# A change to a kernel

A Trainium2 kernel in raw Bass. Each change is traced through the code before it is run; then its result is given, and at the end why.

## The inputs

From the reference program:

~~~python
kernel_name = 'mk_xattn_ffn_d2_seqx_r4_0f9454'
~~~

The reference program's inputs, by name, type and shape:

~~~text
x: float32 [1, 2048, 256]
ctx_1024: float32 [1, 1601, 256]
L0_xattn_Wq: float32 [256, 128]
L0_xattn_Wk: float32 [256, 128]
L0_xattn_Wv: float32 [256, 128]
L0_xattn_Wo: float32 [128, 256]
L0_xattn_bo: float32 [256]
L0_xattn_Wfc: float32 [256, 256]
L0_xattn_ln_gamma: float32 [256]
L0_xattn_ln_beta: float32 [256]
L0_ffn_router_w: float32 [8, 256]
L0_ffn_expert_bias: float32 [8]
L0_ffn_w1: float32 [8, 512, 256]
L0_ffn_w3: float32 [8, 512, 256]
L0_ffn_w2: float32 [8, 256, 512]
L0_ffn_sw1: float32 [2, 512, 256]
L0_ffn_sw3: float32 [2, 512, 256]
L0_ffn_sw2: float32 [2, 256, 512]
L1_xattn_Wq_c: float32 [256, 256]
L1_xattn_bq_c: float32 [256]
L1_xattn_Wk_s: float32 [256, 256]
L1_xattn_bk_s: float32 [256]
L1_xattn_Wv_s: float32 [256, 256]
L1_xattn_bv_s: float32 [256]
L1_xattn_Wq_s: float32 [256, 256]
L1_xattn_bq_s: float32 [256]
L1_xattn_Wk_c: float32 [256, 256]
L1_xattn_bk_c: float32 [256]
L1_xattn_Wv_c: float32 [256, 256]
L1_xattn_bv_c: float32 [256]
L1_xattn_Wg: float32 [256, 512]
L1_xattn_bg: float32 [256]
L1_ffn_gate_W: float32 [8, 256]
L1_ffn_expert_W: float32 [8, 256, 256]
L1_ffn_out_W: float32 [256, 256]
~~~

## The kernel

This version passes the check below. Parts that the changes do not touch are left out, as marked.

~~~python
import concourse.bass as bass
from concourse import mybir
from contextlib import ExitStack
F32 = mybir.dt.float32
F32R = mybir.dt.float32r
I32 = mybir.dt.int32
ALU = mybir.AluOpType
ACT = mybir.ActivationFunctionType
AX = mybir.AxisListType.X
ds = bass.ds
P = 128
D = 256
DC = D // P
S = 2048
NT = S // P
C = 1601
NC = -(-C // P)
# ... lines 18 to 33 left out
def build(nc, A, out):
    top = ExitStack()
    with top:
        def sb(ctx, name, shape, dt=F32):
            return ctx.enter_context(nc.sbuf_tensor(name, shape, dt))
        def split_pair(ctx, name, shape):
            return sb(ctx, name + "_hi", shape, F32R), sb(ctx, name + "_lo", shape, F32R)
        banks = [top.enter_context(nc.psum_tensor(f"bank{i}", [P, 512], F32)) for i in range(0, 4)]
# ... lines 42 to 59 left out
        def sems(ctx, names):
            got = [free_sems.pop(0) for _ in names.split()]
            def give_back(taken):
# ... lines 63 to 65 left out
                for first, last in zip(firsts, lasts):
                    nc.gpsimd.sem_clear(range(first, last + 1))
# ... lines 68 to 80 left out
        def request_shared(ctx, tag, e, raw):
            loaded = sems(ctx, f"{tag}ld1 {tag}ld3 {tag}ld2")
            for k, w in enumerate(("w1T", "w3T", "w2T")):
                waiting_loads.append((raw[:, k * DC * F:(k + 1) * DC * F].rearrange("p (c n) -> p c n", n=F if k < 2 else D),
                                      A[w][e], loaded[k]))
            return loaded
        def closing_expert(raw, w_hi, w_lo, XT_hi, XT_lo, w12, pos, rows_out, first_back, raw_loaded, fw_hi, fw_lo, kept_s):
            tag = "s1"
            NB, FC, TB = S // 512, F // P, 4
            with ExitStack() as ctx:
# ... lines 91 to 97 left out
                (routed_added, stat, inv, normal, turned, t_high, t_low, next_high, next_low, fold_done, fold_high, fold_low) = sems(
                    ctx, "routed_added s1stat s1inv s1normal s1turned s1t_high s1t_low next_high next_low s1fold_done s1fold_high "
                         "s1fold_low")
                wk, wq, wv, bk = fold_parts(fw_hi, fw_lo)
# ... lines 102 to 163 left out
                def _(act):
# ... lines 165 to 178 left out
                    def next_weight(k):
# ... lines 180 to 183 left out
                        act.activation((wk, wq, wv)[k][0][:, :, 0:D], raw_weight(k), ACT.Copy).then_inc(next_high, 1)
                    def folded_weight():
                        act.wait_ge(next_low, 3)
                        act.wait_ge(fold_done, 1)
# ... lines 188 to 214 left out
                def _(dve):
# ... lines 216 to 259 left out
                    def folded_weight():
# ... lines 261 to 265 left out
                        m.then_inc(fold_low, 1)
# ... lines 267 to 299 left out
                def _(pe):
# ... lines 301 to 320 left out
                    def turn(b, h):
# ... lines 322 to 324 left out
                        if b == NB - 2:
                            pe.wait_ge(fold_low, 1)
# ... lines 327 to 354 left out
        def experts(raw, w_hi, w_lo, XT_hi, XT_lo, Fx, LG, w12, pos, table):
# ... lines 356 to 392 left out
            with ExitStack() as outer:
# ... lines 394 to 436 left out
                with ExitStack() as ctx:
# ... lines 438 to 458 left out
                    posf, row, base = (sb(ctx, n, [P, 2 * NT]) for n in ("posf", "row", "base"))
# ... lines 460 to 484 left out
                    def one_hot(eng, k, i):
                        m = k * NT + i
                        eng.tensor_scalar(hot_r[k][:, i, :], lane, row[:, m:m + 1], None, ALU.is_equal).then_inc(hots[k], 1)
# ... lines 488 to 499 left out
                    def _(pool):
                        pool.iota(rank_i.rearrange("p (i e) -> p i e", e=E), pattern=[[0, NT], [-1, E]], base=E,
                                  channel_multiplier=0).then_inc(made, 1)
                        pool.iota(lim_i.rearrange("p (h e i) -> p h e i", h=2, e=E), pattern=[[-P, 2], [0, E], [RT, E]], base=P,
                                  channel_multiplier=0).then_inc(made, 1)
                        pool.iota(tl_i.rearrange("p (i e) -> p i e", e=E), pattern=[[1, NCH], [0, E]], base=0,
                                  channel_multiplier=0).then_inc(made, 1)
                        pool.iota(lane_i, pattern=[[1, P]], base=0, channel_multiplier=0).then_inc(made, 1)
                        pool.iota(chunk_i, pattern=[[P, NL]], base=0, channel_multiplier=0).then_inc(made, 1)
                        pool.iota(ids_i, pattern=[[P, NT]], base=0, channel_multiplier=1).then_inc(made, 1)
# ... lines 510 to 515 left out
                        pool.memset(te[:, NR:NR + 1], float(E + 1)).then_inc(known, 1)
                        pool.wait_ge(whole, 1)
                        pool.affine_select(out=below[:, :], in_=ones[:, :].bitcast(F32), compare_op=ALU.is_gt, fill=0.0,
                                           base=0, pattern=[[1, P]], channel_multiplier=-1).then_inc(known, 1)
# ... lines 520 to 553 left out
                    def _(dve):
# ... lines 555 to 573 left out
                        def link(ins):
                            links[0] += 1
                            ins.then_inc(ch, 1)
                            dve.wait_ge(ch, links[0])
# ... lines 578 to 619 left out
                        def places():
                            first = tiles_b[:, 0, 8:8 + E]
# ... lines 622 to 639 left out
                            dve.tensor_tensor(base[:, :], posf[:, :], row[:, :], ALU.subtract).then_inc(placed, 1)
# ... lines 641 to 766 left out
                with ExitStack() as ctx:
# ... lines 768 to 789 left out
                    def _(pool):
# ... lines 791 to 793 left out
                        for j in range(NR - 1):
                            n = len(chunks_of(j))
                            first = P * chunks_of(j)[0]
# ... lines 797 to 804 left out
                    def _(act):
                        def silu(g, c):
                            act.wait_ge(hd, g * FC + c + 1)
                            act.activation(sil[:, c % 2, :], banks[c % 2][:, 0:RT], ACT.Silu).then_inc(sd, 1)
# ... lines 809 to 946 left out
                    def _(pe):
# ... lines 948 to 1001 left out
                        def slot(kind, j, par, g, s, came, nth):
# ... lines 1003 to 1033 left out
                            if kind == LAST:
                                for c in range(1, FC):
                                    result(*own, c)
                                for which, split in enumerate((w0, w1)):
                                    pe.wait_ge(split, NR + 1)
                                    for k in range(DC):
                                        mm3(pe, banks[2 + which][:, :], up(w_hi, 1 - par, which, k, 0), up(w_lo, 1 - par, which, k, 0),
# ... lines 1041 to 1043 left out
        def first_attention(Q_hi, Q_lo, scale, K_hi, K_lo, V_hi, V_lo, wof, router, wfc, Fx, XT_hi, XT_lo, LG, on_sync,
                            raw, loads, w_hi, w_lo):
            nq, nk, nk_cols = NT, NC, C
# ... lines 1047 to 1050 left out
            with ExitStack() as ctx:
# ... lines 1052 to 1073 left out
                tb = [banks[0], banks[1]]
                ob, jb = banks[2], banks[3]
                featured, f_kept, w_high, w_low = sems(ctx, "featured f_kept w_high w_low")
                LAST = nq - 1
                def feature_bank(n):
                    return banks[n if n < 4 else 2 + n % 2]
# ... lines 1080 to 1087 left out
                def real(j):
                    return 0 <= j < nq
# ... lines 1090 to 1223 left out
                def _(act):
# ... lines 1225 to 1235 left out
                    def finish(i):
                        act.wait_ge(pv_done, i + 1)
                        act.activation(sum_lo[:, :], ob[:, P:2 * P], ACT.Copy).then_inc(f_act, 1)
# ... lines 1239 to 1257 left out
                    for i in range(nq):
# ... lines 1259 to 1272 left out
                        if real(i - 2):
                            finish(i - 2)
# ... lines 1275 to 1284 left out
                    finish(LAST - 1)
# ... lines 1286 to 1290 left out
                    finish(LAST)
# ... lines 1292 to 1343 left out
                def _(dve):
# ... lines 1345 to 1359 left out
                    def finish(i):
                        t = total[:, i:i + 1]
                        dve.wait_ge(exp_done, i + 1)
                        dve.tensor_tensor(t, rsum[:, 0, i:i + 1], rsum[:, 1, i:i + 1], ALU.add).then_inc(inv_done, 1)
                        dve.wait_ge(f_act, i + 1)
                        if i >= 2:
                            dve.wait_ge(cx_split, i - 1)
                        dve.tensor_tensor(cx[:, i % 2, :], ob[:, 0:P], sum_lo[:, :], ALU.add).then_inc(summed, 1)
                        dve.wait_ge(inv_done, 2 * i + 1)
                        dve.reciprocal(RI[:, i:i + 1], t).then_inc(inv_done, 1)
# ... lines 1370 to 1411 left out
                    for i in range(nq):
# ... lines 1413 to 1440 left out
                        if real(i - 2):
                            finish(i - 2)
# ... lines 1443 to 1459 left out
                    finish(LAST - 1)
# ... lines 1461 to 1469 left out
                    finish(LAST)
# ... lines 1471 to 1489 left out
        def first_row(i):
            return max(0, (2 * C * P * i + C - S) // (2 * S))
        def last_row(i):
            return min(C - 1, (2 * C * (P * i + P - 1) + C - S) // (2 * S) + 1)
# ... lines 1494 to 1497 left out
        def fold(pe, keys_w, queries_w, bias_col, m_bank, ready, need, done):
            (k_hi, k_lo), (q_hi, q_lo), (b_hi, b_lo) = keys_w, queries_w, bias_col
            pe.wait_ge(ready, need)
            for m in range(DC):
                x = slice(m * P, (m + 1) * P)
                for c in range(DC):
                    last = mm3(pe, m_bank[m][:, 0:D + 2], k_hi[:, c, x], k_lo[:, c, x], q_hi[:, c, :], q_lo[:, c, :],
                               c == 0, m == 1 and c == DC - 1)
            for m in range(DC):
                x = slice(m * P, (m + 1) * P)
                for c in range(DC):
                    mm3(pe, m_bank[0][:, D + 4 + 2 * m:D + 6 + 2 * m], q_hi[:, c, x], q_lo[:, c, x], b_hi[:, c, :], b_lo[:, c, :],
                        False, False)
            for c in range(DC):
                last = mm3(pe, m_bank[0][:, D + 8:D + 10], b_hi[:, c, 0:1].to_broadcast([P, P]), b_lo[:, c, 0:1].to_broadcast([P, P]),
                           q_hi[:, c, D:D + 2], q_lo[:, c, D:D + 2], False, c == DC - 1)
            last.then_inc(done, 1)
        def cross_phase(raw, raw_loaded, folded_dram, fw_hi, fw_lo, K_hi, K_lo, scores_f, kept_s, kept_c):
            kept = nc.dram_tensor("tokens_kept", (S, D), F32, kind="Internal").ap()
            scale = D ** -0.5
            NB = S // 512
            touching = [[r for r in range(NC) if first_row(i) < (r + 1) * P and last_row(i) >= r * P] for i in range(NT)]
            assert max(len(t) for t in touching) <= 2
            SG, CG = 6, 8
            GROUPS = [(2 * g, 2 if g < SG - 1 else 3) for g in range(SG)] + [(2 * q, 2) for q in range(CG)]
            NG = SG + CG
            TAIL = C - (NC - 1) * P + (C - (NC - 1) * P) % 2
            def in_cross(g):
                return g >= SG
            def chunk(g, t):
                return TAIL if g == SG - 1 and t == 2 else P
            def width(g):
                return sum(chunk(g, t) for t in range(GROUPS[g][1]))
            def per_block(g):
                return 1 if g == SG - 1 else 2
# ... lines 1533 to 1535 left out
            first = [sum(count[:g]) for g in range(NG + 1)]
            group_of = [g for g in range(NG) for _ in range(count[g])]
            NBLK = first[NG]
            NSB = first[SG]
            tiles_before = [sum(n for _, n in GROUPS[:g]) for g in range(NG + 1)]
            def keys_of(n):
                g = group_of[n]
                k = (n - first[g]) * per_block(g)
                return range(k, min(k + per_block(g), keys_in(g)))
            def closes(n):
                return n + 1 == first[group_of[n] + 1]
            def opens(n):
                return n == first[group_of[n]]
            LEAD = 13
            behind = [[] for _ in range(NBLK)]
            for m in range(first[1] + LEAD - first[1], first[SG - 1]):
                behind[m - LEAD].append(m)
            for b, at in enumerate([-5, -5, -4, -2, -2, -1, -1, 0, 0, 0, 1, 1, 1, 2, 2, 2]):
                behind[first[SG - 2] + at].append(first[SG - 1] + b)
            for b in range(7):
                behind[first[SG - 1] + 5 + b].append(first[SG] + b)
            for b, at in enumerate([-2, -1, 0, 1, 2, 2, 2]):
# ... lines 1558 to 1564 stand in the diff
            def spread_step(g):
                return -1 if g == 0 else max_step(g) + 1
            def open_from(g):
                return -1 if g == 0 else spread_step(g) + 1
            def reached(n, ahead):
                m = 0
# ... lines 1571 to 1577 stand in the diff
                V_hi = sb(ctx, "V1_hi", [P, NT * (D + 2)], F32R)
                V_lo = sb(ctx, "V1_lo", [P, NT * D], F32R)
                pt = sb(ctx, "pt", [P, 3, 2, 512], F32R)
                top = sb(ctx, "top", [P, 4])
# ... lines 1582 to 1585 left out
                row_i = sb(ctx, "row_i", [P, NC], I32)
                row_f = sb(ctx, "row_f", [P, NC])
# ... lines 1588 to 1592 left out
                wk, wq, wv, bk = fold_parts(fw_hi, fw_lo)
# ... lines 1594 to 1607 left out
                def tent(i):
                    return tents[i // 3 % 2][:, i % 3 * 2 * P:(i % 3 * 2 + 2) * P]
# ... lines 1610 to 1616 left out
                apart, apart_m, where = rows[:, 1664:1920], rows[:, 1920:2176], rows[:, 2176:2304]
                def row(r):
# ... lines 1619 to 1637 left out
                def place(n):
                    g = group_of[n]
                    b, w = n - first[g], width(g) * len(keys_of(n))
                    if g < SG - 1:
                        t, o = (scores_f, n % 14 * 512) if n % 14 < 8 else (raw, (n % 14 - 8) * 512)
                    elif g == SG - 1:
                        t, o = third_place(b)
                    else:
                        t, o = CROSS_PLACES[g - SG][b]
# ... lines 1647 to 1649 left out
                def place_free(n):
                    g = group_of[n]
                    b = n - first[g]
                    if g < SG - 1:
                        return n - 13
                    if g == SG - 1:
                        return (28, 28, 28, 32, 32, 32, 32, 32, 32, 33, 34, 34, 0, 0, 0, 0)[b]
                    c0, c1 = first[SG], first[SG + 1]
                    if g == SG:
                        return (45, 47, 48, 35, 36, 50, 51)[b]
                    if g == SG + 1:
                        return (52, c0 + 1, c0 + 2, c0 + 3, c0 + 4, 0, 52)[b]
                    if g == SG + 2:
                        return c0 + 6
                    if g == SG + 3:
                        return (c1 + 1, c1 + 2, c1 + 3, c1 + 4, c1 + 5, c1 + 5, c1 + 5)[b]
                    if g == SG + 4:
                        return c1 + 6 if b == 0 else first[SG + 2] + min(b, 5) + (2 if b == 6 else 0)
                    return first[g - 2] + b + 1
# ... lines 1669 to 1673 left out
                (fold_high, fold_low, fold_done, fold_kept_high, fold_kept_low, late_high, late_low) = sems(
                    ctx, "fold_high fold_low fold_done fold_kept_high fold_kept_low late_high late_low")
# ... lines 1676 to 1679 left out
                (row_known, tent_step, tent_done, rows_high, rows_split) = sems(
                    ctx, "row_known tent_step tent_done rows_high rows_split")
# ... lines 1682 to 1686 left out
                weighted_bank = [wide[:, 0:512], wide[:, 512:1024], banks[2]]
                mb = banks[3]
                turning = [wide[:, 1024:1536], wide[:, 1536:2048]]
                LAST = NT - 1
                def jb(i):
                    return score_bank[0] if i == LAST else banks[0]
                def xb(i):
                    return score_bank[1] if i == LAST else banks[1 + i % 2]
# ... lines 1695 to 1705 left out
                def unit_bank(u):
                    return banks[u % 3] if u < NU else banks[u % 2]
                def token_half(h):
                    return slice((3 * 4 + 2 * h) * P, (3 * 4 + 2 * h + 2) * P)
                def key_units_behind(n):
                    if n < first[SG - 2] + 5:
                        return range(0)
                    if n < first[SG - 1]:
                        return range(n - first[SG - 2] - 5, n - first[SG - 2] - 4)
                    b = n - first[SG - 1]
                    return range(3 + b, 4 + b) if b < 5 else range(0)
                def value_units_behind(n):
                    b = n - first[SG - 1]
# ... lines 1719 to 1722 left out
                def post(n):
                    g = group_of[n]
                    q, b = g - SG, n - first[g]
                    return (b, 2 * q - 2, 2 * q - 1) if q >= 0 else (-1, -9, -9)
                def real(i):
                    return 0 <= i < NT
                @blk.sync
                def _(sp):
# ... lines 1731 to 1735 left out
                    sp.wait_ge(low_done, first[SG - 1] + 3)
# ... lines 1737 to 1754 left out
                def _(pe):
                    pe.sem_inc(unit_done, 2)
                    def unit(u):
                        kind, b, h = UNITS[u]
                        if u >= 3:
                            pe.wait_ge(unit_low, u - 2)
                        bank = unit_bank(u)
                        if kind == "v":
                            x = slice(b * P, (b + 1) * P)
                            for c in range(DC):
                                m = mm3(pe, bank[:, 0:D + 2], XT_hi[:, c, x], XT_lo[:, c, x], wv[0][:, c, :], wv[1][:, c, :],
                                        c == 0, c == DC - 1)
                        else:
                            x, y = slice(b * 512, (b + 1) * 512), slice(h * P, (h + 1) * P)
                            for c in range(DC):
                                m = mm3(pe, bank[:, :], wk[0][:, c, y], wk[1][:, c, y], XT_hi[:, c, x], XT_lo[:, c, x],
                                        c == 0, c == DC - 1)
                        m.then_inc(unit_done, 1)
# ... lines 1773 to 1779 left out
                    def key_unit(j):
# ... lines 1781 to 1785 left out
                        for c in range(DC):
                            m = mm3(pe, unit_bank(u)[:, 0:n], wk[0][:, c, h * P:(h + 1) * P], wk[1][:, c, h * P:(h + 1) * P],
# ... lines 1788 to 1805 left out
                    def score(n):
                        g = group_of[n]
                        w, x = width(g), slice(GROUPS[g][0] * P, GROUPS[g][0] * P + width(g))
                        q_hi, q_lo = (XT_hi, XT_lo) if in_cross(g) else (CT_hi, CT_lo)
                        if n >= 2:
                            pe.wait_ge(evacuated, n - 1)
                        if in_cross(g):
                            pe.wait_ge(unit_low, NU + NKS if n >= NSB + 6 else NU + min(NKS, 2 + 2 * ((n - NSB) // 2)))
                        else:
                            pe.wait_ge(unit_low, 6 if n < 6 else 16)
                        for j, k in enumerate(keys_of(n)):
                            y = slice(k * P, (k + 1) * P)
                            for c in range(DC):
                                m = mm3(pe, score_bank[n % 2][:, j * w:(j + 1) * w], K_hi[:, c, y], K_lo[:, c, y], q_hi[:, c, x], q_lo[:, c, x],
                                        j == 0 and c == 0, k == keys_of(n)[-1] and c == DC - 1)
                        m.then_inc(scored, 1)
                    def max_turn(g):
                        pe.wait_ge(folded, g + 1)
                        if g:
                            pe.wait_ge(lowered, first[g])
                        for t in range(GROUPS[g][1]):
# ... lines 1827 to 1829 left out
                    def spread_turn(g):
                        pe.wait_ge(spread, g + 1)
                        for t in range(GROUPS[g][1]):
# ... lines 1833 to 1835 left out
                    def weighted(n):
                        g = group_of[n]
# ... lines 1838 to 1841 left out
                        elif g == SG:
                            pe.wait_ge(unit_low, NV + min(NC, keys_of(n)[-1] + 1))
                        hi, lo = pt[:, n % 3, 0, :], pt[:, n % 3, 1, :]
                        for t in range(GROUPS[g][1]):
                            if opens(n) and g:
                                pe.wait_ge(finished, tiles_before[g - 1] + min(t + 1, GROUPS[g - 1][1]))
                            dst = weighted_bank[t][0:chunk(g, t), :]
                            for j, k in enumerate(keys_of(n)):
# ... lines 1850 to 1852 left out
                                m = pe.matmul(dst[:, 0:D + 2], lo[:, x], v_hi(k), start=False, stop=closes(n) and k == keys_of(n)[-1])
                            if closes(n) and t + 1 < GROUPS[g][1]:
                                m.then_inc(summed, 1)
                        m.then_inc(weighted_done, 1)
                    def interpolate(i):
                        pe.wait_ge(tent_done, i + 1)
# ... lines 1859 to 1862 left out
                        elif i == LAST:
                            pe.wait_ge(evacuated, NBLK)
                        else:
                            pe.wait_ge(biased, i)
                        for n, r in enumerate(touching[i]):
                            t, x = tent(i)[:, n * P:(n + 1) * P], slice(r * P, (r + 1) * P)
# ... lines 1869 to 1912 left out
                    def closing_step(b, u, v):
# ... lines 1914 to 1931 left out
                        if b == 5 and real(u):
                            x_turn(u)
                        if b == 5 and real(u + 2):
# ... lines 1935 to 1959 stand in the diff
                        weighted(n)
                        for j in value_units_behind(n):
# ... lines 1962 to 1969 stand in the diff
                        for g in range(1, NG):
                            if max_step(g) == n:
                                max_turn(g)
# ... lines 1973 to 1990 left out
                def _(act):
                    def unit(u):
                        kind, b, h = UNITS[u]
                        act.wait_ge(unit_done, u + 1)
                        bank = unit_bank(u)
                        if kind == "k":
                            act.activation(K_hi[:, h, b * 512:(b + 1) * 512], bank[:, :], ACT.Identity,
                                           bias=kept_s[:, 2 * h:2 * h + 1]).then_inc(unit_high, 1)
                        else:
                            act.activation(v_hi(b)[:, 0:D], bank[:, 0:D], ACT.Copy).then_inc(unit_high, 1)
# ... lines 2001 to 2010 left out
                    def fold_weight(k):
                        act.wait_ge(raw_loaded[3 + k], 16)
                        src = two(raw[:, (3 + k) * 512:(4 + k) * 512])
                        if k == 0:
                            act.wait_ge(unit_done, 16)
                            m = act.activation(wk[0], src, ACT.Copy)
                        elif k == 1:
                            act.activation(bk[0], BKS.unsqueeze(2).to_broadcast([P, DC, 2]), ACT.Copy)
                            act.activation(wq[0][:, :, D:D + 2], BQC.unsqueeze(2).to_broadcast([P, DC, 2]), ACT.Copy)
                            m = act.activation(wq[0][:, :, 0:D], src, ACT.Copy)
                        else:
                            act.wait_ge(unit_done, NU)
                            m = act.activation(wv[0][:, :, 0:D], src, ACT.Copy)
                        m.then_inc(fold_high, 1)
                    def folded_weight():
                        act.wait_ge(fold_done, 1)
                        for c in range(DC):
                            act.activation(wk[0][:, c, :], banks[c][:, 0:D], ACT.Copy)
                            act.activation(wv[0][:, c, D:D + 2], banks[c][:, D:D + 2], ACT.Copy)
                        act.activation(kept_c[:, :], banks[0][:, D + 4:D + 10], ACT.Copy).then_inc(fold_kept_high, 1)
# ... lines 2031 to 2036 left out
                    def value_unit(i):
# ... lines 2038 to 2043 left out
                        act.wait_ge(weighted_done, first[SG - 1] + i + 1)
                        act.activation(v_hi(i)[:, 0:D], unit_bank(u)[:, 0:D], ACT.Copy).then_inc(unit_high, 1)
                    def evacuate(n):
                        g = group_of[n]
                        w = width(g)
                        act.wait_ge(scored, n + 1)
                        if place_free(n) > 0:
                            act.wait_ge(low_done, place_free(n))
                        if 11 <= n < 14:
                            act.wait_ge(fold_low, n - 10)
                        if g == SG - 1 and n == first[g] + 12:
                            act.wait_ge(x_kept, 16 * NB)
                        if n == first[SG + 1] + 5:
                            act.wait_ge(rows_split, 2)
                        if n < first[1]:
                            act.wait_ge(unit_low, 1 + max(UNITS.index(("v", k, 0)) for k in keys_of(n)))
                        if g == SG + 2:
                            act.wait_ge(rows_split, NC)
                        if g == SG:
                            act.wait_ge(unit_low, NV + sum(k not in EARLY for k in range(keys_of(n)[-1] + 1)))
                        for j, k in enumerate(keys_of(n)):
                            m = act.activation(place(n)[:, j * w:(j + 1) * w], score_bank[n % 2][:, j * w:(j + 1) * w], ACT.Identity,
                                               bias=(t_c if in_cross(g) else t_s)[:, k:k + 1])
                        m.then_inc(evacuated, 1)
                    def spread_max(g):
# ... lines 2069 to 2071 left out
                        for t in range(GROUPS[g][1]):
# ... lines 2073 to 2078 left out
                    def high(n):
# ... lines 2080 to 2083 left out
                        act.activation(pt[:, n % 3, 0, 0:width(group_of[n]) * len(keys_of(n))], src, ACT.Copy).then_inc(high_done, 1)
# ... lines 2085 to 2089 left out
                    def x_split(i):
                        act.wait_ge(x_turned, i + 1)
                        if i >= 2:
                            act.wait_ge(second_done, i - 1)
                        act.activation(xt(i)[0], two(xb(i)[:, 0:D]), ACT.Copy).then_inc(x_high, 1)
# ... lines 2095 to 2113 left out
                    def normalise(i):
                        act.wait_ge(inv, 3 * i + 3)
                        if i:
                            act.wait_ge(x_turned, i)
                        act.activation(xn, token(i), ACT.Identity, bias=SHIFT[:, i:i + 1],
# ... lines 2119 to 2157 stand in the diff
                        if b == 1 and real(u):
                            gate_high(u)
                        if b == 3 and real(v):
                            copy(v)
                        if b == 3 and real(v - 2):
                            x_split(v - 2)
                        if b == 4 and real(v - 2):
# ... lines 2165 to 2174 stand in the diff
                        if b == 2 and real(u):
                            squash(u)
                        if b == 4 and real(u):
# ... lines 2178 to 2193 left out
                    for n in range(NBLK):
                        b, u, v = post(n)
                        early_step(b, u, v)
# ... lines 2197 to 2206 left out
                        for m in behind[n]:
                            evacuate(m)
# ... lines 2209 to 2230 left out
                    x_split(LAST - 2)
# ... lines 2232 to 2236 left out
                    x_split(LAST - 1)
# ... lines 2238 to 2240 left out
                    x_split(LAST)
# ... lines 2242 to 2244 left out
                def _(pool):
                    four = slice(12, 16)
                    r, h = RSTD[:, four], SHIFT[:, four]
                    pool.iota(row_i[:, :], pattern=[[P, NC]], base=0, channel_multiplier=1).then_inc(row_known, 1)
                    pool.wait_ge(row_known, 1)
                    pool.tensor_copy(row_f[:, :], row_i[:, :]).then_inc(row_known, 1)
                    pool.wait_ge(row_known, 2)
                    pool.tensor_scalar(no_key[:, :], row_f[:, NC - 1:NC], C - 0.5, -1.0e30, ALU.is_gt, ALU.mult).then_inc(row_known, 1)
# ... lines 2253 to 2261 left out
                    def link(ins):
                        steps[0] += 1
                        ins.then_inc(tent_step, 1)
                        pool.wait_ge(tent_step, steps[0])
# ... lines 2266 to 2282 stand in the diff
                        if i >= 6:
                            pool.wait_ge(between, i - 5)
                        pool.tensor_scalar(tent(i)[:, 0:n * P], d, 0.0, None, ALU.max).then_inc(tent_done, 1)
                        pool.wait_ge(tent_done, i + 1)
                    def split_rows(k):
                        a, z = ROW_CHUNKS[k]
                        pool.wait_ge(rows_high, k + 1)
                        pool.tensor_tensor(of_rows(CT_lo, a, z), rows_of(a, z), of_rows(CT_hi, a, z).bitcast(F32),
                                           ALU.subtract).then_inc(rows_split, z - a)
# ... lines 2292 to 2299 left out
                    def inverse(i):
                        pool.wait_ge(stat, 2 * i + 2)
                        one = RSTD[:, i:i + 1]
                        pool.tensor_scalar(one, MV[:, 2 * i + 1:2 * i + 2], EPS, None, ALU.add).then_inc(inv, 1)
                        pool.wait_ge(inv, 3 * i + 1)
# ... lines 2305 to 2310 stand in the diff
                    tents_of(1)
                    for i in range(NT):
                        mix(i)
# ... lines 2314 to 2317 left out
                def _(dve):
                    def unit(u):
                        kind, b, h = UNITS[u]
                        bank = unit_bank(u)
                        dve.wait_ge(unit_high, u + 1)
                        if kind == "k":
                            s = slice(b * 512, (b + 1) * 512)
                            dve.scalar_tensor_tensor(out=K_lo[:, h, s], in0=bank[:, :], scalar=kept_s[:, 2 * h:2 * h + 1],
                                                     in1=K_hi[:, h, s].bitcast(F32), op0=ALU.add,
                                                     op1=ALU.subtract).then_inc(unit_low, 1)
                        else:
                            dve.tensor_tensor(v_lo(b), bank[:, 0:D], v_hi(b)[:, 0:D].bitcast(F32), ALU.subtract)
                            dve.tensor_scalar(t_s[:, b:b + 1], bank[:, D:D + 1], kept_s[:, 4:5], None, ALU.add).then_inc(unit_low, 1)
# ... lines 2331 to 2335 left out
                    def fold_weight(k):
                        dve.wait_ge(fold_high, k + 1)
                        src = two(raw[:, (3 + k) * 512:(4 + k) * 512])
                        if k == 0:
                            m = dve.tensor_tensor(wk[1], src, wk[0].bitcast(F32), ALU.subtract)
                        elif k == 1:
                            dve.tensor_tensor(bk[1], BKS.unsqueeze(2).to_broadcast([P, DC, 2]), bk[0].bitcast(F32), ALU.subtract)
                            dve.tensor_tensor(wq[1][:, :, D:D + 2], BQC.unsqueeze(2).to_broadcast([P, DC, 2]),
                                              wq[0][:, :, D:D + 2].bitcast(F32), ALU.subtract)
                            m = dve.tensor_tensor(wq[1][:, :, 0:D], src, wq[0][:, :, 0:D].bitcast(F32), ALU.subtract)
                        else:
                            m = dve.tensor_tensor(wv[1][:, :, 0:D], src, wv[0][:, :, 0:D].bitcast(F32), ALU.subtract)
                        m.then_inc(fold_low, 1)
                    def folded_weight():
                        dve.wait_ge(fold_kept_high, 1)
                        for c in range(DC):
                            dve.tensor_tensor(wk[1][:, c, :], banks[c][:, 0:D], wk[0][:, c, :].bitcast(F32), ALU.subtract)
                            m = dve.tensor_tensor(wv[1][:, c, D:D + 2], banks[c][:, D:D + 2], wv[0][:, c, D:D + 2].bitcast(F32),
# ... lines 2354 to 2375 left out
                    def maximum(n):
                        g = group_of[n]
                        w = width(g) * len(keys_of(n))
                        dve.wait_ge(evacuated, n + 1)
                        if opens(n):
                            if g:
                                dve.wait_ge(max_turned, g)
                            if g == SG:
# ... lines 2384 to 2388 left out
                        if closes(n):
# ... lines 2390 to 2394 left out
                    def tops(g):
                        dve.wait_ge(max_turned, g + 1)
                        m = dve.reduce_max(top[:, 0:2], mb[:, 0:2 * P].rearrange("p (k n) -> p k n", n=P), AX)
                        if GROUPS[g][1] == 3:
# ... lines 2399 to 2401 left out
                    def subtract(n):
                        g = group_of[n]
# ... lines 2404 to 2407 left out
                    def low(n):
                        w = width(group_of[n]) * len(keys_of(n))
# ... lines 2410 to 2412 left out
                    def finish(g, t):
                        i, n = GROUPS[g][0] + t, chunk(g, t)
                        src, one = weighted_bank[t], inverse_sum[0:n, t:t + 1]
                        j = tiles_before[g] + t
                        if t + 1 < GROUPS[g][1]:
                            dve.wait_ge(summed, tiles_before[g] - g + t + 1)
                        else:
                            dve.wait_ge(weighted_done, first[g + 1])
# ... lines 2421 to 2429 left out
                        else:
# ... lines 2431 to 2433 left out
                            dst, bv = row(i), BV_C
                        dve.scalar_tensor_tensor(out=dst[0:n, :], in0=src[0:n, 0:D], scalar=one, in1=bv[0:n, :], op0=ALU.mult,
                                                 op1=ALU.add).then_inc(finished, 1)
                    def x_split(i):
                        dve.wait_ge(x_high, i + 1)
                        dve.tensor_tensor(xt(i)[1], two(xb(i)[:, 0:D]), xt(i)[0].bitcast(F32), ALU.subtract).then_inc(x_low, 1)
# ... lines 2440 to 2465 left out
                    def softly(i, k):
# ... lines 2467 to 2490 left out
                        elif k == 7:
                            r = dve.scalar_tensor_tensor(out=w[:, 0:1], in0=c1, scalar=-float(E), in1=p[:, 0:1],
# ... lines 2493 to 2505 left out
                    for u in range(2):
                        unit(u)
                    for i in range(12, 16):
                        dve.bn_stats(out=stats[:, 6 * i:6 * i + 6], in_=X[:, tile(i)]).then_inc(stat3, 1)
# ... lines 2510 to 2539 stand in the diff
                    maximum(12)
                    def soft_end(i):
                        for k in range(2, 8):
# ... lines 2543 to 2546 left out
                    def early_step(b, u, v):
                        if b == 1 and real(u):
                            gate_low(u)
                        if b == 2 and real(u):
                            bias(u)
                        if b == 3 and real(v - 2):
                            x_split(v - 2)
                        if b == 4 and real(v):
                            gate_low(v)
                        if b == 5 and real(v):
                            bias(v)
                        if b == 6 and real(u):
                            x_split(u)
# ... lines 2560 to 2582 left out
                            add(v - 2, 0)
                            add(v - 2, 1)
                    late_weights = ((g_hi, g_lo, rawg), (wa_hi, wa_lo, two(EW[:, 0, :])), (*ewb, two(EW[:, 1, :])),
                                    (rt_hi, rt_lo, two(rt_raw[:, :])))
# ... lines 2587 to 2595 stand in the diff
                            subtract(m)
                        for m in range(high_end[n], high_end[n + 1]):
                            low(m)
                        late_step(b, u, v)
# ... lines 2600 to 2627 left out
                    x_split(LAST - 2)
# ... lines 2629 to 2637 left out
                    x_split(LAST - 1)
                    soft_start(LAST - 1)
                    x_split(LAST)
# ... lines 2641 to 2648 left out
        with ExitStack() as ph:
            w12 = sb(ph, "w12", [P, 2, NT])
            pos = sb(ph, "pos", [P, 2, NT], mybir.dt.uint32)
            table = sb(ph, "table", [P, NR + 1], I32)
# ... lines 2653 to 2670 left out
            assert CP < W < 2 * CP and 2 * CP + S <= 2 * W
            V_hi, V_lo = (t[:, 0:CP].rearrange("p (k n) -> p k n", n=HA) for t in (two_experts_hi, two_experts_lo))
            K_hi, K_lo = (t[:, CP:2 * CP].rearrange("p (c n) -> p c n", c=1) for t in (two_experts_hi, two_experts_lo))
            Q_hi, Q_lo = (t[:, 2 * CP:2 * CP + S].rearrange("p (c n) -> p c n", c=1) for t in (two_experts_hi, two_experts_lo))
            with ExitStack() as ctx:
# ... lines 2676 to 2678 left out
                fold_hi, fold_lo = split_pair(ctx, "fold", [P, 3 * DC * D])
# ... lines 2680 to 2686 left out
                (first_high, first_low, second_high, second_low, ctx_high, ctx_low0, ctx_low, fold_high, fold_low, folded, fold_kept,
                 fold_stored) = sems(ctx, "first_high first_low second_high second_low ctx_high ctx_low0 ctx_low fold_high fold_low "
# ... lines 2689 to 2705 left out
                def bank_of(u):
                    return banks[u % 4]
# ... lines 2708 to 2727 left out
                def _(sp):
# ... lines 2729 to 2731 left out
                    def context(b):
                        x = slice(512 * b, min(512 * b + 512, C))
# ... lines 2734 to 2835 left out
                def _(pool):
# ... lines 2837 to 2839 left out
                    pool.affine_select(out=ident[:, :], in_=ident[:, :], compare_op=ALU.not_equal, fill=1.0, base=0,
                                       pattern=[[-1, P]], channel_multiplier=1).then_inc(ident_known, 1)
                    pool.memset(ctf[:, :, C:CP], 0.0).then_inc(padded, 1)
# ... lines 2843 to 2863 left out
                    pool.tensor_tensor(fold_lo[:, :], fold_raw[:, :], fold_hi[:, :].bitcast(F32), ALU.subtract).then_inc(fold_low, 1)
# ... lines 2865 to 2931 left out
                def _(pe):
# ... lines 2933 to 2942 left out
                    def unit(u):
# ... lines 2944 to 2983 left out
                    def fold():
                        pe.wait_ge(fold_low, 1)
                        pe.wait_ge(t_low, 3)
                        eh, el = (t[:, :].rearrange("p (c n) -> p c n", n=D) for t in (fold_hi, fold_lo))
                        for e in range(2):
                            for h in range(DC):
                                x = slice(h * P, (h + 1) * P)
                                for c in range(DC):
                                    m = mm3(pe, turning[0][e][:, h * D:(h + 1) * D], eh[:, e * DC + c, x], el[:, e * DC + c, x],
                                            eh[:, 2 * DC + c, :], el[:, 2 * DC + c, :], h == 0 and c == 0, h == 1 and c == DC - 1)
                            m.then_inc(folded, 1)
                    pe.wait_ge(ident_known, 1)
                    for _ in range(28):
                        pe.transpose(banks[3][:, 0:P], ident[:, :], ident[:, :])
                    pe.wait_ge(first_low, 1)
                    for u in range(4):
                        unit(u)
                    turn(0)
                    unit(4)
                    turn(1)
                    unit(5)
                    unit(6)
                    pe.wait_ge(first_low, 2)
                    unit(7)
                    turn(2)
                    unit(8)
                    turn(3)
                    unit(9)
                    fold()
                    for u in range(10, 13):
                        unit(u)
# ... lines 3015 to 3022 left out
            fw_hi, fw_lo = (t[:, 0:2 * W - DC * S] for t in (two_experts_hi, two_experts_lo))
            K_hi, K_lo = (t[:, 2 * W - DC * S:2 * W].rearrange("p (c s) -> p c s", c=DC) for t in (two_experts_hi, two_experts_lo))
            assert 1536 + DC * D <= 2 * W - DC * S
# ... lines 3026 to 3035 left out
def kernel(**inputs):
# ... lines 3037 to 3055 left out
    out = nc.dram_tensor("out", (1, S, D), _mybir.dt.float32, kind="ExternalOutput").ap()
# ... lines 3057 to 3059 left out
~~~

## The check

Each version is built for the chip and then run in the instruction-level simulator with its race detector on. The run must end, and the outputs must be finite and agree with the reference within bounds. A version can fail by a data race, a semaphore race, a deadlock, NaN or inf, wrong values, a read of memory that it has not written, or a refusal by the build. The simulator fills memory that was never written with NaN and refuses most reads of bytes that still belong to an earlier tile.

## Change 1, to the kernel above

~~~diff
--- before.py
+++ after.py
@@ -1558,7 +1558,7 @@
                 behind[first[SG] + at].append(first[SG + 1] + b)
             for g in range(SG + 2, NG):
                 for b in range(count[g]):
-                    behind[first[g - 1] + b - 4].append(first[g] + b)
+                    behind[first[g - 1] + b - (4 if g == SG + 2 else 5)].append(first[g] + b)
             scored_at = {m: n for n in range(NBLK) for m in behind[n]}
             def max_step(g):
                 return -1 if g == 0 else scored_at[first[g + 1] - 1] + 1
@@ -1571,7 +1571,7 @@
                 while m < NBLK and m <= n + ahead and open_from(group_of[m]) <= n:
                     m += 1
                 return m
-            sub_end = [reached(n, 5 if n < first[SG - 1] else 4) for n in range(-1, NBLK)]
+            sub_end = [reached(n, 5) for n in range(-1, NBLK)]
             exp_end = [sub_end[0]] + sub_end[0:NBLK]
             high_end = [min(reached(n, 2), e) for n, e in zip(range(-1, NBLK), exp_end)]
             with ExitStack() as ctx:
@@ -1935,25 +1935,25 @@
                             interpolate(u + 2)
                         if b == 6 and real(u):
                             first_products(u)
-                    for u in range(2, 9):
+                    for u in range(2, 11):
                         unit(u)
                     turn_tokens(0)
-                    unit(9)
-                    unit(10)
+                    unit(11)
                     turn_tokens(1)
-                    for u in range(11, 14):
-                        unit(u)
+                    unit(12)
+                    unit(13)
                     pe.wait_ge(t_low3, 2)
                     for b in range(count[0]):
                         score(b)
                         for u in late_units(b):
                             unit(u)
                     score(8)
+                    score(9)
                     max_turn(0)
-                    score(9)
                     score(10)
                     spread_turn(0)
                     score(11)
+                    fold(pe, wk, wq, bk, (banks[0], banks[1]), fold_low, 3, fold_done)
                     score(12)
                     for n in range(NBLK):
                         b, u, v = post(n)
@@ -1962,8 +1962,6 @@
                             value_unit(j)
                         for m in behind[n]:
                             score(m)
-                        if n == 6:
-                            fold(pe, wk, wq, bk, (banks[0], banks[1]), fold_low, 3, fold_done)
                         for j in key_units_behind(n):
                             key_unit(j)
                         closing_step(b, u, v)
@@ -2119,39 +2117,37 @@
                                        scale=RSTD[:, i:i + 1]).then_inc(normal, 1)
                     act.activation(V_hi[:, :].rearrange("p (k n) -> p k n", n=D + 2)[:, :, D:D + 2],
                                    ident[:, 0:2 * NT].rearrange("p (k n) -> p k n", n=2), ACT.Identity, bias=1.0, scale=0.0)
-                    for u in range(4):
+                    for u in range(7):
                         unit(u)
                     normalise_last(0)
-                    unit(4)
+                    unit(7)
                     normalise_last(1)
-                    for u in range(5, 9):
+                    for u in range(8, 12):
                         unit(u)
                     token_high(0)
-                    unit(9)
-                    unit(10)
+                    unit(12)
                     token_high(1)
-                    for u in range(11, 14):
-                        unit(u)
+                    unit(13)
                     for b in range(count[0]):
                         evacuate(b)
                         for u in late_units(b):
                             unit(u)
+                        if 4 < b < 7:
+                            fold_weight(b - 5)
                     evacuate(8)
-                    fold_weight(0)
+                    evacuate(9)
+                    fold_weight(2)
                     spread_max(0)
-                    evacuate(9)
-                    fold_weight(1)
                     evacuate(10)
                     exponent(0)
                     high(0)
                     exponent(1)
                     high(1)
-                    fold_weight(2)
                     evacuate(11)
                     exponent(2)
-                    evacuate(12)
                     exponent(3)
                     exponent(4)
+                    evacuate(12)
                     def early_step(b, u, v):
                         if b == 0 and real(u - 2):
                             keep_first(u - 2)
@@ -2165,10 +2161,10 @@
                             keep_first(v - 2)
                         if b == 4 and real(v):
                             gate_high(v)
+                        if b == 6 and real(u):
+                            x_split(u)
                         if b == 6 and real(u + 2):
                             copy(u + 2)
-                        if b == 6 and real(u):
-                            x_split(u)
                     def middle_step(b, u, v):
                         if b == 1 and real(v - 2):
                             normalise(v - 2)
@@ -2266,17 +2262,18 @@
                     def tents_of(i):
                         n = len(touching[i])
                         d, m = apart[:, 0:n * P], apart_m[:, 0:n * P]
-                        link(pool.iota(apart_m[:, 0:P].bitcast(I32), pattern=[[2 * C, P]], base=2 * C * P * i + C - S,
-                                       channel_multiplier=0))
-                        link(pool.tensor_copy(where, apart_m[:, 0:P].bitcast(I32)))
-                        link(pool.tensor_scalar(where, where, 0.5 / S, 0.0, ALU.mult, ALU.max))
+                        at, middle = i * C * P / S, 0 < i < LAST
+                        if not middle:
+                            link(pool.tensor_scalar(apart_m[:, 0:P], where, at, 0.0, ALU.add, ALU.max))
                         for k, rr in enumerate(touching[i]):
-                            link(pool.tensor_scalar(apart[:, k * P:(k + 1) * P], where, float(C - 1), row_f[:, rr:rr + 1],
-                                                    ALU.min, ALU.subtract))
-                        link(pool.tensor_scalar(m, d, -1.0, 0.0, ALU.mult, ALU.max))
-                        link(pool.tensor_scalar(d, d, 0.0, None, ALU.max))
-                        link(pool.tensor_tensor(d, d, m, ALU.add))
-                        link(pool.tensor_scalar(d, d, -1.0, 1.0, ALU.mult, ALU.add))
+                            x, row = apart[:, k * P:(k + 1) * P], row_f[:, rr:rr + 1]
+                            if middle:
+                                link(pool.tensor_scalar(x, where, at, row, ALU.add, ALU.subtract))
+                            else:
+                                link(pool.tensor_scalar(x, apart_m[:, 0:P], float(C - 1), row, ALU.min, ALU.subtract))
+                        link(pool.tensor_scalar(m, d, -1.0, 1.0, ALU.mult, ALU.add))
+                        link(pool.tensor_scalar(d, d, 1.0, None, ALU.add))
+                        link(pool.tensor_tensor(d, d, m, ALU.min))
                         if i == 0:
                             pool.wait_ge(unit_done, NV + NC)
                             pool.wait_ge(weighted_done, NSB)
@@ -2305,6 +2302,9 @@
                         pool.tensor_tensor(one, one, mhalf[:, 0:1], ALU.pow).then_inc(inv, 1)
                         pool.wait_ge(inv, 3 * i + 2)
                         pool.tensor_scalar(SHIFT[:, i:i + 1], MV[:, 2 * i:2 * i + 1], one, -1.0, ALU.mult, ALU.mult).then_inc(inv, 1)
+                    link(pool.iota(apart_m[:, 0:P].bitcast(I32), pattern=[[2 * C, P]], base=C - S, channel_multiplier=0))
+                    link(pool.tensor_copy(where, apart_m[:, 0:P].bitcast(I32)))
+                    link(pool.tensor_scalar(where, where, 0.5 / S, None, ALU.mult))
                     tents_of(0)
                     for k in range(len(ROW_CHUNKS)):
                         split_rows(k)
@@ -2510,30 +2510,28 @@
                     dve.wait_ge(stat3, 4)
                     for i in range(12, 16):
                         dve.bn_aggr(out=MV[:, 2 * i:2 * i + 2], in_=stats[:, 6 * i:6 * i + 6]).then_inc(stat3, 1)
-                    for u in range(2, 9):
+                    for u in range(2, 12):
                         unit(u)
                     token_low(0)
-                    unit(9)
-                    unit(10)
+                    unit(12)
                     token_low(1)
-                    for u in range(11, 14):
-                        unit(u)
+                    unit(13)
                     for b in range(count[0]):
                         maximum(b)
                         for u in late_units(b):
                             unit(u)
+                        if 4 < b < 7:
+                            fold_weight(b - 5)
                     maximum(8)
-                    fold_weight(0)
                     tops(0)
+                    fold_weight(2)
                     maximum(9)
-                    fold_weight(1)
                     maximum(10)
                     subtract(0)
                     subtract(1)
                     low(0)
                     subtract(2)
                     low(1)
-                    fold_weight(2)
                     maximum(11)
                     subtract(3)
                     subtract(4)
@@ -2587,9 +2585,11 @@
                     for n in range(NBLK):
                         b, u, v = post(n)
                         if closes(n):
-                            for t in range(GROUPS[group_of[n]][1]):
+                            finish(group_of[n], 0)
+                        early_step(b, u, v)
+                        if closes(n):
+                            for t in range(1, GROUPS[group_of[n]][1]):
                                 finish(group_of[n], t)
-                        early_step(b, u, v)
                         for m in behind[n - 1] if n else ():
                             maximum(m)
                         for m in range(sub_end[n], sub_end[n + 1]):
~~~

### Trace

1. Hunks in order.
 - `behind[...]`: lead 5 instead of 4 for groups from SG+3; moves score/evacuate/maximum and `max_step`.
 - `sub_end`: lead 5 everywhere.
 - PE preamble: unit/turn_tokens order; `score(9)` before `max_turn(0)`; `fold` into `banks[0]`, `banks[1]` moves from n == 6 to before `score(12)`.
 - ACT and DVE preambles: matching order; `fold_weight(0)`, `(1)` at b = 5, 6; `fold_weight(2)` near tops/spread.
 - ACT `early_step`: `x_split(u)` before `copy(u + 2)`.
 - Pool `tents_of`: `where` is computed once; clamps only for i = 0 and LAST; min-based tent.
 - DVE: `finish(g, 0)`, `early_step`, remaining finishes.

2. Lead 5: does the score order stay ascending? Cross groups have 13 keys, so 7 blocks. Write c1 = first[SG+1]. SG+2 is placed at c1-4..c1+2, SG+3 at c1+2..c1+8, and SG+4 at c1+9 onward. `behind[c1+2]` holds SG+2 b6 and then SG+3 b0, in append order, so the semaphore counts stay ascending.

3. Can an earlier evacuate wait for a low not yet reachable? SG+3 b sits at step c1+2+b and needs `low_done` c1+1..c1+5, which is behind the step. SG+4 b0 at c1+9 needs c1+6; b6 at first[SG+2]+8 needs first[SG+2]+7. Later groups sit at first[g-2]+b+2 and need first[g-2]+b+1, one less than the step. DVE at that step has gone up to two blocks further. The overwrite guard itself is unchanged: `act.wait_ge(low_done, place_free(n))`. `CROSS_PLACES` is left out, so the slot map stays unseen.

4. Can `max_turn` deadlock? It waits `lowered, first[g]`. For SG+3 it falls at first[SG+2]+2 and needs subtracts through first[SG+2]+6; a lead of 5 gets there at step first[SG+2]+1. The next opening maximum, SG+4 b0, is scored at first[SG+2]+2 and handled by DVE a step later, after PE's `max_turn(SG+3)`. For SG the last score is at first[SG-1]+11, so max_step is +12; needed subtracts through +15 come by step +10. No cycle appears.

5. Does lead 5 subtract a block of an unopened group? `reached` still stops on `open_from(group_of[m]) <= n`. SG+3 opens at first[SG+2]+4 and then takes b0..b2, all scored by first[SG+2]+1 and beyond that spread. `high_end` stays at lead 2, so the three `pt` slots are still written at most two blocks ahead.

6. Preamble units. PE runs 2..10, tokens 0, 11, tokens 1, 12, 13. Unit 10 waits `unit_low` 8, so DVE unit 7, so ACT unit 7, which follows `normalise_last(0)`; that depends on Pool's statistics, not on PE unit 11. Unit 11 needs unit 8, unit 12 needs unit 9, unit 13 needs unit 10; all precede ACT's and DVE's token calls. ACT's `token_high(0)` follows unit 11, and PE has issued `turn_tokens(0)` before it. All 14 units still precede `pe.wait_ge(t_low3, 2)`, so no unit moves across the last token block.

7. `fold_weight(0)` at b = 5: could ACT wait for a unit that PE issues only after ACT moves? It needs `unit_done` 16, that is units 0..15 given `pe.sem_inc(unit_done, 2)`. `score(n)` for n >= 6 waits `unit_low` 16, so 14 and 15 must come by b = 5 in any passing order of `late_units`, and the loops agree across the engines. It overwrites `wk` only after those key units. `fold_weight(1)` writes `wq` and `bk`, which the printed `unit` never reads.

8. Cycle through fold. PE: score 8, 9, max_turn(0), 10, spread_turn(0), 11, fold, 12. ACT: evacuate 8, 9, fold_weight(2), spread_max(0), evacuate 10, exponents 0 and 1, evacuate 11, exponents 2..4, evacuate 12. DVE: maximum(8), tops(0), fold_weight(2), maximum 9 and 10, subtracts. `maximum(8)` opens group 1 and needs `max_turned` 1: PE reaches it after score 9, which needs evacuated 8. Fold needs `fold_low` 3: DVE's third call needs ACT's third, which needs only the load and `unit_done` NU, already past. Evacuate 11 needs scored 12 and `fold_low` 1. Score 12 needs evacuated 11. Exponents 3 and 4 need subtracts 3 and 4, which stand after maximum(11) and before maximum(12). All move.

9. Is fold's PSUM free? Late units write `banks[u % 3]`; their ACT and DVE readers stand before `fold_weight(2)` in each FIFO queue, and DVE's increment comes on its completion. The weighted banks are wide's first half and `banks[2]`, and max turns use `banks[3]`. The `score_bank` line is left out, but scores already ran between fold and its readers in the old order. Cross units in `banks[u % 2]` come after the folded weights, at positions that did not move. The PSUM page's rule on keeping engines apart by bank is met by `pe.wait_ge(ready, need)`.

10. The raw sources: evacuate 11..13 write raw columns 1536, 2048, 2560, guarded by `act.wait_ge(fold_low, n - 10)`. Each slot's reader is the fold_weight counted. Closed.

11. ACT `x_split(u)` before `copy(u + 2)`: PE at b == 5 does x_turn(u) and then interpolate(u + 2), so the new order follows the producer. `second_done` for u-2's tile comes from earlier PE work. The x_split sequence and the copy sequence each keep their own order, so the counts stand.

12. DVE finish split. `finish(g, 0)` waits `summed`; early_step at b = 6 does `x_split(u)`, which waits ACT's early_step of the same step, and that needs nothing from `finish(g, 1)`. PE's `weighted` needs `finished` only at the opening block of the next group. For context groups, post gives (-1, -9, -9), so early_step is empty. `finished` increments in the same order.

13. Tent arithmetic. The base is (3202p - 447)/4096, exact in fp32; at = i*100.0625. For i = 1 the minimum is 99.95 > 0; for i = 14 the maximum is about 1400.9 + 99.2 = 1500 < 1600, so no clamp is needed. i = 15 reaches 1600.1 and takes `min` with C-1; i = 0 starts at -0.11 and takes `max`. Then min(d+1, 1-d) equals 1-|d|, and the final max with 0 is kept. For i = 0 and 15 `apart_m[:, 0:P]` is read by every subtract before `m` overwrites it, each through `link`.

14. Operands: add immediate then subtract a [P,1] fp32 pointer has the old form; `ALU.min` on a Pool tensor_tensor is plain elementwise fp32 in SBUF. The local name `row` hides the function only inside `tents_of`, which does not call it. `where` gets written by `link(pool.tensor_copy(where, ...))` before `tents_of(0)`, and every link waits, as the GPSIMD page asks between the Q7 cores.

15. Does `where` survive from Pool's start to tent 15? It is rows[:, 2176:2304], beside `apart`. In the old code the first tent wrote this region before any wait on `weighted_done`, and kept `apart` alive across the wait for NSB. Later tents rewrote `where` throughout the cross phase. Another engine's write there would already have been unordered with these. `split_rows` writes `CT_lo`, not rows. `mix(i)` and the row map are left out, so a Pool-side scratch use of `where` cannot be ruled out.

16. Weighing. No step found a cycle, an unguarded overwrite or a numeric error. The riskiest new access is the long-lived `where`, closed only by region use inferred from the old rewrites; next is the early fold, closed by `pe.wait_ge(ready, need)` with 3. The forecast is a pass, with wrong values through a reused `where` as the main remaining risk.

Verdict before the run: it passes the check (chance of passing: 82 in 100).

### Result

The version was refused by the build.

~~~text
AssertionError: tensor_tensor on nc.gpsimd: min with in0 dt.float32, in1 dt.float32 and out dt.float32 has no Pool-engine datapath: with a floating-point out the Pool engine runs only pow, or add, subtract and mult on floating-point inputs (neuron-cc: NCC_IBIR766 "the Pool engine only supports pow/add/subtract/mult for float TensorTensor", or NCC_IXCG966 / NCC_IXCG083 when in0 is a 32- or 64-bit integer); use nc.vector.tensor_tensor
  line 3032, in build: cross_phase(shared_raw, raw_loaded, folded_dram, fw_hi, fw_lo, K_hi, K_lo, Fx, kept_s, kept_c)
  line 2240, in cross_phase: @blk.gpsimd
  line 2308, in _: tents_of(0)
  line 2276, in tents_of: link(pool.tensor_tensor(d, d, m, ALU.min))
~~~

## Trying a fix

The message refuses `link(pool.tensor_tensor(d, d, m, ALU.min))`, reached through `tents_of(0)`: with a float output, a two-tensor instruction on Pool may only be pow, add, subtract or mult. The change set this off by replacing the old add of the two clamped parts with a minimum of `d + 1` and `1 - d`. Trace step 14 called that minimum plain elementwise work and so missed the limit. The limit concerns `tensor_tensor`; `tensor_scalar` with `ALU.min` and an immediate already stood in the passing kernel. A repair has to supply 1 - |d| with a legal last combination. Since |d| = max(d, 0) - min(d, 0), the two scalar lines can make m = max(d, 0) and d = min(d, 0) + 1, and a subtract then gives 1 - |d|. That keeps three instructions and keeps the work on Pool, so no new semaphore is needed. No other printed Pool `tensor_tensor` uses min or max.

~~~diff
--- before.py
+++ after.py
@@ -2272,7 +2272,7 @@
                             else:
                                 link(pool.tensor_scalar(x, apart_m[:, 0:P], float(C - 1), row, ALU.min, ALU.subtract))
-                        link(pool.tensor_scalar(m, d, -1.0, 1.0, ALU.mult, ALU.add))
-                        link(pool.tensor_scalar(d, d, 1.0, None, ALU.add))
-                        link(pool.tensor_tensor(d, d, m, ALU.min))
+                        link(pool.tensor_scalar(m, d, 0.0, None, ALU.max))
+                        link(pool.tensor_scalar(d, d, 0.0, 1.0, ALU.min, ALU.add))
+                        link(pool.tensor_tensor(d, d, m, ALU.subtract))
                         if i == 0:
                             pool.wait_ge(unit_done, NV + NC)
~~~

Subtract is a legal Pool form. For d > 0 the result is 1 - d, otherwise d + 1, so the following max with 0 yields the same tent. The same three linked writes remain, `m` is made before `d` is overwritten, and no count or space changes. The refusal stopped the build before any simulation, so a second fault may be hidden: a reuse of the long-lived `where`, the early fold, or the lead of 5 over the unseen `CROSS_PLACES`. Chance of passing: 77 in 100.

The patched version passed the check.

The run confirms that the build accepts the subtract form and that the outputs agree; the patched version was not run on a chip. The patch cures the fault and gives up nothing: the hoisted `where`, the conditional clamps and the instruction count of the failing version stay. The message offers another place, `nc.vector.tensor_tensor`, which would need semaphores between Pool and DVE. No run tested the early fold or the lead of 5 alone.

## Why change 1 failed

The deciding rule comes from the build's message: the operations allowed to a Pool `tensor_tensor` with a floating-point output are a short list, and the minimum is not among them. Before the change these lines were protected because the clamped halves were joined by an add, and every `max` and `min` stood in a `tensor_scalar`, a different instruction. The traceback ends in the first tent, so no schedule or semaphore count plays a part.

On a chip. The build refuses this version, so no program exists and nothing reaches a chip.

The trace in hindsight. Step 14 went wrong: "`ALU.min` on a Pool tensor_tensor is plain elementwise fp32 in SBUF". It took elementwise work in SBUF as proof that the operation is legal, and checked dtype and memory but not the pair of instruction form and ALU operation.

The printed code gave a warning, though not the rule. The other `tensor_tensor` lines printed for Pool use `ALU.subtract`, `ALU.add` or `ALU.pow`, while `max` and `min` appear in `tensor_scalar`; the diff itself replaced an `add` by a `min`.

Step 13's arithmetic recounts correctly: the tent was right in value, but one instruction was not allowed. Steps 15 and 16 named reuse of `where` as the main risk. The patched version keeps that hoisted `where` and passes the check. The forecast in step 16 falls with step 14.

To carry over. When a rewrite of Pool arithmetic changes the ALU operation of a `tensor_tensor` with floating-point output, check that operation against what the message names: pow, or add, subtract and mult when the inputs are floating-point too. That `tensor_scalar` takes `min` or `max` on Pool does not show that `tensor_tensor` does.
